# A change to a kernel

A Trainium2 kernel in raw Bass. Each change is traced through the code before it is run; then its result is given, and at the end why.

## The inputs

The reference program's inputs, by name, type and shape:

~~~text
L0_attn_x: float32 [2, 1024, 128]
L0_attn_Wqkv: float32 [128, 384]
L0_attn_Wo: float32 [128, 128]
L0_ffn_sg: float32 [352, 128]
L0_ffn_su: float32 [352, 128]
L0_ffn_sd: float32 [128, 352]
L0_ffn_rg: float32 [7, 352, 128]
L0_ffn_ru: float32 [7, 352, 128]
L0_ffn_rd: float32 [7, 128, 352]
L0_ffn_wr: float32 [7, 128]
L0_ffn_rb: float32 [7]
L1_attn_ln_gamma: float32 [128]
L1_attn_ln_beta: float32 [128]
L1_attn_W_qkv: float32 [384, 128]
L1_attn_b_qkv: float32 [384]
L1_attn_W_out: float32 [128, 128]
L1_attn_b_out: float32 [128]
L1_ffn_wq: float32 [128, 128]
L1_ffn_wk: float32 [128, 128]
L1_ffn_wv: float32 [128, 128]
L1_ffn_wp: float32 [128, 128]
L1_ffn_wo: float32 [128, 128]
L1_ffn_ln1_g: float32 [128]
L1_ffn_ln1_b: float32 [128]
L1_ffn_ln2_g: float32 [128]
L1_ffn_ln2_b: float32 [128]
L1_ffn_sel_w: float32 [128, 32]
L1_ffn_keys: float32 [32, 128, 128]
L1_ffn_values: float32 [32, 128, 128]
~~~

## The kernel

This version passes the check below. Parts that the changes do not touch are left out, as marked.

~~~python
from contextlib import ExitStack, contextmanager
import numpy as np
import concourse.bass as bass
from concourse import mybir
from concourse.alu_op_type import AluOpType as ALU
F32 = mybir.dt.float32
F32R = mybir.dt.float32r
BF16 = mybir.dt.bfloat16
ACT = mybir.ActivationFunctionType
AX = mybir.AxisListType
P = 128
NB, L = 2, 1024
H, DH = 16, 8
NH = NB * H
TT = NB * L // P
GT, GW = 4, 512
# ... lines 17 to 19 left out
SCALE = DH ** -0.5
KR = 32
MROW = 24
TERMS = 3
Q_PARTS, K_PARTS = (0, 0, 1), (0, 1, 0)
VC = 32
NE0, FI = 8, 352
FCH = [(0, 128), (128, 128), (256, 96)]
NE1 = 32
SLOTS = 4
def tables():
    t = np.arange(L, dtype=np.float32)
    inv = (1.0 / 10000.0 ** (np.arange(0, DH, 2, dtype=np.float32) / DH)).astype(np.float32)
    ang = (t[:, None] * inv[None, :]).astype(np.float32)
    ang = np.tile(np.concatenate([ang, ang], 1), (1, H)).T.astype(np.float64)
    sign = np.where(np.arange(P) % DH < DH // 2, -1.0, 1.0)[:, None]
# ... lines 36 to 41 left out
class Steps:
    def __init__(self, eng, sem):
        self.eng, self.sem, self.base, self.k, self.i, self.per = eng, sem, 0, 0, None, 0
    def now(self):
        return self.base + self.k if self.i is None else self.base + self.i * self.per + self.k
    def __call__(self, ins):
        ins.then_inc(self.sem, 1)
        self.k += 1
    def settle(self):
        self.eng.wait_ge(self.sem, self.now())
# ... lines 52 to 59 left out
def two_layers(nc, A, out):
    with ExitStack() as ctx:
        def sb(name, shape, dt=F32):
            return ctx.enter_context(nc.sbuf_tensor(name, shape, dt))
        def two(name, shape):
            with nc.sbuf_tensor(name + "_r", shape, F32R) as rounded:
                pass
            return sb(name, shape), rounded
        def sem(name):
            return ctx.enter_context(nc.semaphore(name))
        PS = ctx.enter_context(nc.psum_tensor("PS", [P, 8, GW], F32))
        def bank(b, dt=F32):
            return PS[:, b, :] if dt == F32 else PS[:, b, :].bitcast(dt)
# ... lines 73 to 78 left out
        X = sb("X", [P, TT, P])
        SRC = sb("SRC", [P, TT, P])
        XT = sb("XT", [P, TT * P])
        ident = sb("ident", [P, P])
        w_qkv = sb("w_qkv", [P, 3, 5 * P])
        w_out = sb("w_out", [P, 3, P])
        rope, rope_r = two("rope", [P, 2, L])
        rel = sb("rel", [P, 2, L])
        cols = sb("cols", [P, 8])
        rows = sb("rows", [P, 3, P])
        w_rt0 = sb("w_rt0", [P, 8])
        w_rt1 = sb("w_rt1", [P, NE1])
        Qs, Qs_r = two("Qs", [P, SLOTS, L])
        Ks, Ks_r = two("Ks", [P, SLOTS, L])
        Vt, Vt_r = two("Vt", [P, NH, QT, DH])
        Va = sb("Va", [P, SLOTS, QT, VC])
        M = sb("M", [P, SLOTS, QT])
        MT = sb("MT", [QT, SLOTS, P], F32R)
        PR, PR_r = two("PR", [P, 4, L])
        Ob = sb("Ob", [P, 2, 256])
        Ws, Ws_r = two("Ws", [KR, SLOTS, 2 * P])
        Ah = sb("Ah", [P, 2, L], F32R)
        Al = sb("Al", [P, 2, L], F32R)
        Eh = sb("Eh", [P, L], F32R)
        El = sb("El", [P, L], F32R)
        BIG, BIG_r = two("BIG", [P, 2 * QT * 4 * P])
        wp32 = BIG[:, 0:2 * P]
        Ahs = [Ah[:, 0, :], Ah[:, 1, :], BIG_r[:, 0:L], BIG_r[:, 2 * L:3 * L]]
        Als = [Al[:, 0, :], Al[:, 1, :], BIG_r[:, L:2 * L], BIG_r[:, 3 * L:4 * L]]
        wpp = BIG_r[:, 1024:1024 + 4 * P].rearrange("p (j f) -> p j f", j=2)
        st = sb("st", [P, GT, 6])
        mv = sb("mv", [P, GT, 2])
        sd = sb("sd", [P, 2, GT])
        xn = sb("xn", [P, GT, P])
        xTs = sb("xTs", [P, GW])
        qk = sb("qk", [P, 2, GW])
# ... lines 115 to 121 stand in the diff
        lg, lg2 = (BIG[:, k * 1024:k * 1024 + TT * (NE1 + 8)].rearrange("p (t x) -> p t x", t=TT) for k in range(2))
        gate = BIG[:, 2048:2048 + TT * NE1].rearrange("p (t x) -> p t x", t=TT)
        GTs = BIG[0:NE1, 4096:4096 + TT * P]
        m8 = sb("m8", [P, TT, 8])
        rp = sb("rp", [P, TT, 8])
        sm = sb("sm", [P, 2, TT])
        nil = sb("nil", [P, 1])
        gb = [Qs[:].rearrange("p s t -> p (s t)")[:, k * TT * P:(k + 1) * TT * P] for k in range(2)] + \
            [Ks[:].rearrange("p s t -> p (s t)")[:, TT * P:2 * TT * P]]
        wg = Ks[:].rearrange("p s t -> p (s t)")[:, 0:4 * FI].rearrange("p (s a f) -> p s a f", s=2, a=2)
        wd = Ks[:].rearrange("p s t -> p (s t)")[:, 4 * FI:4 * FI + 6 * P].rearrange("p (s c f) -> p s c f", s=2, c=3)
        h0 = BIG[:, 0:3 * GW].rearrange("p (c t) -> p c t", c=3)
        h0p = BIG_r[:, 3 * GW:15 * GW].rearrange("p (r a c t) -> p r a c t", r=2, a=2, c=3)
        sg = SRC[:].rearrange("p t d -> p (t d)")[:, 0:3 * GW].rearrange("p (c t) -> p c t", c=3)
        xw = rt
        xwp = [t[:].rearrange("p (a t) -> p a t", a=2) for t in (Eh, El)]
        wgp = [t.rearrange("p (r k f) -> p r k f", r=2, k=2) for t in (
            PR_r[:, 2:4, :].rearrange("p a t -> p (a t)")[:, 0:4 * FI],
            Vt_r[:].rearrange("p n k d -> p (n k d)")[:, 0:4 * FI])]
        wdp = rope_r[:].rearrange("p a t -> p (a t)")[:, 0:12 * P]\
            .rearrange("p (a r c f) -> p a r c f", a=2, r=2, c=3)
        we = Ks[:].rearrange("p s t -> p (s t)")[:, 0:4 * P].rearrange("p (s a f) -> p s a f", s=2, a=2)
        XTh, XTl = (t[:].rearrange("p a t -> p (a t)") for t in (Ah, Al))
        wsp = PR_r[:, 2:4, :].rearrange("p a (s k r f) -> p (a s) k r f", s=2, k=2, r=2)
        hf, hhi, hlo = (t[:, 4 * k * GW:4 * (k + 1) * GW].rearrange("p (a t) -> p a t", a=4)
                        for k, t in enumerate((BIG, BIG_r, BIG_r)))
        acc = PR[:].rearrange("p a (b t) -> p (a b) t", b=2)[:, 0:NG, :]
        x_in = [sem(f"x_in{g}") for g in range(NG)]
        w_in, rope_in, c_in = map(sem, "w_in rope_in c_in".split())
        stage = {e: sem(f"stage_{e}") for e in ("sp", "act", "pool", "pe", "dve")}
        own_dve, own_pool, own_act = sem("own_dve"), sem("own_pool"), sem("own_act")
        rs_in, rs_ok, rs_out, src_ok, xadd_ok = map(sem, "rs_in rs_ok rs_out src_ok xadd_ok".split())
        at_in = [sem(f"at_in{s}") for s in range(2)]
        atn_ok, wo_ok, var_ok, sd_ok, xn_ok, xT_ok, xs_ok, xs_used = map(
            sem, "atn_ok wo_ok var_ok sd_ok xn_ok xT_ok xs_ok xs_used".split())
        proj_ok, split_k, stq_out, stk_out, v_ok, xres = map(
            sem, "proj_ok split_k stq_out stk_out v_ok xres".split())
        qin_ok = sem("qin_ok")
        kin_ok, split_q, lgt_ok, ex_in, ex_ok, gate_ok, gtp_ok, gt_ok = map(
            sem, "kin_ok split_q lgt_ok ex_in ex_ok gate_ok gtp_ok gt_ok".split())
        w_out_ok = sem("w_out_ok")
        wp_in, table_in, table_split, wsplit = map(sem, "wp_in table_in table_split wsplit".split())
        qk_in = [sem(f"qk_in{s}") for s in range(SLOTS)]
        m_in = [sem(f"m_in{s}") for s in range(SLOTS)]
        o_out = [sem(f"o_out{s}") for s in range(2)]
        v_ready, s_done, max_done, mt_done, mt_copied = map(
            sem, "v_ready s_done max_done mt_done mt_copied".split())
        st_done, exp_done, pv_done, o_copied = map(
            sem, "st_done exp_done pv_done o_copied".split())
        pad_in, khi_ok, qhi_ok = map(sem, "pad_in khi_ok qhi_ok".split())
        ws_in = [sem(f"ws_in{s}") for s in range(SLOTS)]
        prep_ps, prep_mul, prep_add, prep_hi, prep_split = map(
            sem, "prep_ps prep_mul prep_add prep_hi prep_split".split())
        ew_in = [sem(f"ew_in{s}") for s in range(2)]
        gb_in = [sem(f"gb_in{s}") for s in range(3)]
        gt_ok_a, gt_out, hlo_ok_d = map(sem, "gt_ok_a gt_out hlo_ok_d".split())
        acc_zero = sem("acc_zero")
        g_ps, u_ps, xw_ok, sg_ok, h_ok, dn_ok, acc_ok = map(
            sem, "g_ps u_ps xw_ok sg_ok h_ok dn_ok acc_ok".split())
        whi_ok = sem("whi_ok")
        w0_ok, xhi_ok, xlo_ok, hi_ok, lo_ok = map(sem, "w0_ok xhi_ok xlo_ok hi_ok lo_ok".split())
        key_ps, hf_ok, hhi_ok, hlo_ok, wsp_ok, val_ok = map(
            sem, "key_ps hf_ok hhi_ok hlo_ok wsp_ok val_ok".split())
        y_out = sem("y_out")
        block = ctx.enter_context(nc.Block())
        N_CONST = 7
        def meet(eng, me, k):
            if k not in MEETINGS:
                return
            k = MEETINGS.index(k) + 1
# ... lines 192 to 207 left out
        def _(e):
# ... lines 209 to 213 left out
                    e.dma_start(ident[:], A["ident"]).then_inc(w_in, 16)
                    e.dma_start(w_qkv[:, 0, :], A["w_qkv"][:, 0, :]).then_inc(w_in, 16)
            e.dma_start(rope[:], A["rope"]).then_inc(rope_in, 16)
            for d, src, w in ((q_stack, 0, L), (k_stack, 1, L), (w_stack, 0, 2 * P)):
                e.dma_start(d[:, MROW:KR, :], A["pad"][src:src + 1, :, 0:w].broadcast_to([NH, KR - MROW, w]))\
                    .then_inc(pad_in, 16)
            loads = [(w_qkv[:, 1:3, :], A["w_qkv"][:, 1:3, :]), (w_out[:], A["w_out"]), (cols[:], A["cols"]),
                     (rows[:], A["rows"]), (rel[:], A["rel"][:, 1:3, :]), (w_rt0[:], A["w_rt0"]), (w_rt1[:], A["w_rt1"])]
            for dst, src in loads:
                e.dma_start(dst, src).then_inc(c_in, 16)
            assert len(loads) == N_CONST
            def q_out(a, g):
                b, half = g // 2, g % 2
                if a == 0:
                    e.wait_ge(split_q, g + 1)
                else:
# ... lines 230 to 236 stand in the diff
                    e.wait_ge(split_k, g + 1)
                else:
# ... lines 239 to 245 stand in the diff
            def sums_out(k, b):
                e.wait_ge(rs_ok, NB * k + b + 1)
                e.dma_start(r_dram[b].rearrange("h g (a q) -> (h g) a q", a=2), rs[:, b, :]).then_inc(rs_out, 16)
                e.wait_ge(rs_out, 16 * (NB * k + b + 1))
            def attention_in(k, b, half):
                u = 4 * k + 2 * b + half
                e.wait_ge(atn_ok, max(0, u - 1))
                heads = o_dram[H * b:H * b + H]
                for n in range(2):
                    g, q = 2 * half + n, slice(n * 256, (n + 1) * 256)
                    e.dma_start(atu[:, half, 0, q], heads[:, g, 0:DH, :]).then_inc(at_in[half], 16)
                    e.dma_start(atu[:, half, 1, q], r_dram[b, :, g, :].unsqueeze(1).broadcast_to([H, DH, 256]))\
                        .then_inc(at_in[half], 16)
            def load_qk(n, s):
                for to, of in ((Qs_r, q_stack), (Ks_r, k_stack)):
                    for r in range(4):
# ... lines 262 to 266 left out
            def attention(a):
# ... lines 268 to 297 left out
                for half in range(2):
                    attention_in(a, 0, half)
# ... lines 300 to 311 left out
            def gates_out(k):
                for g in range(NG):
# ... lines 314 to 317 left out
                    e.dma_start(g_dram[:, g * GW:(g + 1) * GW], GTs[:, g * GW:(g + 1) * GW]).then_inc(gt_out, 16)
# ... lines 319 to 336 left out
            QKV = [0, 2, 3]
            def front(f):
# ... lines 339 to 341 left out
                if f == 3:
                    e.dma_start(PR[:, 3, :], A["rel"][:, 0, :]).then_inc(table_in, 16)
                    e.wait_ge(wsplit, 1)
                    for b in range(NB):
                        for c in range(TERMS):
                            e.dma_start(w_stack[b * H:(b + 1) * H, c * DH:(c + 1) * DH, :],
                                        wpp[:, K_PARTS[c], :].bitcast(F32)).then_inc(w_out_ok, 16)
                if f in (1, 4):
                    for s in range(2):
                        load_expert(f // 4, s, s)
                if k is not None:
                    sums_out(k, 1)
                for g in range(NG):
                    if k is not None and g < 2:
                        attention_in(k, 1, g)
                    if f not in QKV:
                        continue
                    a = QKV.index(f)
                    if g == 2:
                        e.wait_ge(stq_out, 16 * TERMS * (4 * a + 2))
                        e.wait_ge(stk_out, 16 * TERMS * (4 * a + 2))
                        e.wait_ge(pad_in, 16 * 3)
                        if f == 3:
                            e.wait_ge(w_out_ok, 16 * 6)
                            load_rel(0, 0)
                        else:
                            load_qk(0, 0)
                    q_out(a, g)
                    k_out(a, g)
                    if g == 2:
                        for n in range(1, 3):
                            if f == 3:
                                load_rel(n, n)
                            else:
                                load_qk(n, n)
                if f in QKV:
                    e.wait_ge(stq_out, 16 * 12 * (QKV.index(f) + 1))
                    e.wait_ge(stk_out, 16 * 12 * (QKV.index(f) + 1))
            def attention1():
                e.dma_start(wp32, A["wpT"]).then_inc(wp_in, 16)
                attention(1)
            plan = [lambda: front(0), lambda: attention(0), lambda: front(1), lambda: experts(0), lambda: front(2),
                    attention1, lambda: front(3), lambda: attention(2), lambda: front(4), lambda: experts(1)]
            for k, run in enumerate(plan):
                run()
                meet(e, "sp", k + 1)
            o_t = out.rearrange("(t p) d -> p t d", p=P)
            for g in range(NG):
                e.wait_ge(xres, 4 + g + 1)
                e.dma_start(o_t[:, GT * g:GT * g + GT, :], X[:, GT * g:GT * g + GT, :]).then_inc(y_out, 16)
            e.wait_ge(y_out, 16 * NG)
        @block.tensor
        def _(e):
            start(e, "pe")
            e.wait_ge(w_in, 16 * 2)
            def products_read(n):
                e.wait_ge(qin_ok, n)
                e.wait_ge(kin_ok, n)
                e.wait_ge(v_ok, n)
            def transpose(dst, src):
                return e.transpose(dst, src, ident[:])
            def front(f):
                a = {1: 0, 3: 1, 4: 2}.get(f)
                a2 = {0: 0, 2: 1, 3: 2}.get(f)
# ... lines 406 to 421 left out
                for g in range(NG):
# ... lines 423 to 430 left out
                    if a2 is not None:
                        products_read(4 * a2 + g)
                        for w, bk in ((2, 3), (3, 4), (0, 1), (1, 2)):
                            if f == 0 or w % 2 == 0:
                                e.matmul(bank(bk), w_qkv[:, a2, w * P:(w + 1) * P], xTs[:], start=True, stop=True)\
                                    .then_inc(proj_ok, 1)
                        for t in range(GT):
                            m = e.matmul(PS[:, 5, t * P:(t + 1) * P], xTs[:, t * P:(t + 1) * P],
                                         w_qkv[:, a2, 4 * P:5 * P], start=True, stop=True)
                        m.then_inc(proj_ok, 1)
# ... lines 441 to 446 left out
                if a2 is None:
# ... lines 448 to 450 left out
            def attention(a):
                HB = NH * a
                def scores(n, s, qt):
                    e.wait_ge(max_done, 8 * (HB + n) + qt + 1)
                    for kh in range(2):
                        rows_ = slice((2 + kh) * KR, (3 + kh) * KR)
                        m = e.matmul(bank(2 + 2 * (qt % 2) + kh), Qs_r[rows_, s, qt * P:(qt + 1) * P],
                                     Ks_r[rows_, s, kh * GW:(kh + 1) * GW], start=True, stop=True)
# ... lines 459 to 463 left out
                def turned(n, s, x):
# ... lines 465 to 472 left out
                    e.matmul(bank(RING[(x if x < 4 else x + 1) % 3]), Ks_r[rows_, s, kt * P:(kt + 1) * P],
                             Qs_r[rows_, s, qh * GW:(qh + 1) * GW], start=True, stop=True).then_inc(st_done, 1)
# ... lines 475 to 525 left out
            def relative_attention():
                HB = 2 * NH
                def prep(n, s, p, block):
# ... lines 529 to 534 left out
                    e.matmul(bank(7), Ws_r[:, s, (p % 2) * P:(p % 2 + 1) * P],
                             Qs_r[0:KR, s, (p // 2) * GW:(p // 2 + 1) * GW], start=True, stop=True)\
                        .then_inc(prep_ps, 1)
                def stack_scores(n, s, qt, bk=2):
                    e.wait_ge(max_done, 2 + 8 * (HB + n) + qt - (2 if isinstance(n, int) and n < 2 else 0))
                    for kh in range(2):
                        rows_ = slice((2 + kh) * KR, (3 + kh) * KR)
                        e.matmul(bank(bk + kh), Qs_r[rows_, s, qt * P:(qt + 1) * P],
                                 Ks_r[rows_, s, kh * GW:(kh + 1) * GW], start=True, stop=False)
                def scores(n, s, qt, bk=2):
                    if qt % 4 == 0:
                        e.wait_ge(prep_split, 2 * n + qt // 4 + 1)
                    for kh in range(2):
                        m = e.matmul(bank(bk + kh), Ahs[s][:, qt * P:(qt + 1) * P], Eh[:, kh * GW:(kh + 1) * GW],
                                     start=False, stop=True)
                    m.then_inc(s_done, 1)
                def stack_turned(n, s, kt):
                    for qh in range(2):
                        e.wait_ge(exp_done, 2 + 16 * (HB + n) + 2 * (kt - 2) + qh + 1)
                        rows_ = slice(qh * KR, (qh + 1) * KR)
                        e.matmul(bank(TURN[kt % 2][qh]), Ks_r[rows_, s, kt * P:(kt + 1) * P],
                                 Qs_r[rows_, s, qh * GW:(qh + 1) * GW], start=True, stop=False)
                def turned(n, s, kt):
                    for qh in range(2):
                        for k, (a_part, e_part) in enumerate(((Ahs, El), (Als, Eh), (Ahs, Eh))):
                            m = e.matmul(bank(TURN[kt % 2][qh]), e_part[:, kt * P:(kt + 1) * P],
                                         a_part[s][:, qh * GW:(qh + 1) * GW], start=False, stop=(k == 2))
# ... lines 562 to 600 left out
                for n in range(2):
                    for half in range(2):
                        for p in range(2 * half, 2 * half + 2):
# ... lines 604 to 606 left out
                        for qt in range(4 * half, 4 * half + 4):
# ... lines 608 to 618 left out
            def zero_acc(k):
                e.wait_ge(acc_zero, k + 1)
                for b in range(4, 8):
                    e.matmul(bank(b), acc[:, 0, 0:P], acc[:, 0, :], start=True, stop=True, skip_group_check=True)
# ... lines 623 to 627 left out
            def experts0():
                zero_acc(0)
                x_parts = (XTh, XTl)
                def down(v, par, tg, c):
                    lo, w = FCH[c]
                    e.wait_ge(lo_ok, 3 * v + c + 1)
                    m = three(bank(4 + tg), [wdp[0:w, par, r, c, :] for r in range(2)],
# ... lines 635 to 637 left out
                def up(place, par, tg, c, k):
                    lo, w = FCH[c]
                    h = [xwp[r][:, tg % 2, :] for r in range(2)] if k else \
                        [x_parts[r][:, tg * GW:(tg + 1) * GW] for r in range(2)]
                    three(PS[0:w, (6 * tg + place) % 4, :], [wgp[par][:, r, k, lo:lo + w] for r in range(2)], h, True)\
# ... lines 643 to 678 left out
            def experts1():
                zero_acc(1)
                def values(s, tg):
                    three(bank(4 + tg), [wsp[:, s, 1, r, :] for r in range(2)], (hhi[:, tg, :], hlo[:, tg, :]), False)\
# ... lines 683 to 688 left out
                def unit(i, s, tg):
# ... lines 690 to 699 left out
                    cols_ = slice(tg * GW, (tg + 1) * GW)
                    three(bank(tg), [wsp[:, s, 0, r, :] for r in range(2)],
# ... lines 702 to 731 left out
        def _(e):
# ... lines 733 to 738 left out
            def layernorm(src, dst, before, done):
# ... lines 740 to 751 left out
                for t in range(GT):
                    ins = e.tensor_scalar(dst[:, t, :], src[:, t, :], mv[:, t, 0:1], sd[:, 1, t:t + 1],
                                          ALU.subtract, ALU.mult)
# ... lines 755 to 758 left out
            def front(f):
                a = {1: 0, 3: 1, 4: 2}.get(f)
                a2 = {0: 0, 2: 1, 3: 2}.get(f)
                def heads_in(g):
                    if a is None or g >= NG:
                        return
                    half = g % 2
                    e.wait_ge(at_in[half], 16 * 4 * (2 * a + g // 2 + 1))
                    e.tensor_tensor(atn[:, half, :], atu[:, half, 0, :], atu[:, half, 1, :], ALU.mult)\
# ... lines 768 to 795 left out
                for g in range(NG):
# ... lines 797 to 799 left out
                    if a2 is not None:
                        project(f, a2, g)
                if a2 is None:
                    route(f)
            def project(f, a2, g):
                b, half = g // 2, g % 2
                pr = 5 * g if f == 0 else 20 + 12 * (a2 - 1) + 3 * g
                tok = slice(half * GW, (half + 1) * GW)
                k_in = kin[g % 2]
                if f == 0:
                    e.wait_ge(split_k, 4 * a2 + max(0, g - 1))
                    e.wait_ge(rope_in, 16)
                    e.wait_ge(proj_ok, pr + 2)
                    own(e.tensor_tensor(rt[:, 0, :], bank(3), rope[:, 0, tok], ALU.mult))
                    own(e.tensor_tensor(rt[:, 1, :], bank(4), rope[:, 1, tok], ALU.mult))
                    own.settle()
                    e.tensor_tensor(k_in, rt[:, 0, :], rt[:, 1, :], ALU.add).then_inc(kin_ok, 1)
                    e.wait_ge(kin_ok, 4 * a2 + g + 1)
                    e.wait_ge(proj_ok, pr + 4)
                    e.wait_ge(split_q, g)
                    own(e.tensor_tensor(rt[:, 0, :], bank(1), rope[:, 0, tok], ALU.mult))
                    own(e.tensor_tensor(rt[:, 1, :], bank(2), rope[:, 1, tok], ALU.mult))
                    own.settle()
                    e.tensor_tensor(qk[:, 0, :], rt[:, 0, :], rt[:, 1, :], ALU.add).then_inc(qin_ok, 1)
                if f == 2:
                    e.wait_ge(proj_ok, pr + 3)
                    for t in range(GT):
                        m = e.tensor_tensor(Vt[:, H * b:H * b + H, half * GT + t, :],
                                            PS[:, 5, t * P:(t + 1) * P].rearrange("p (h d) -> p h d", h=H),
                                            rows[:, 0, :].rearrange("p (h d) -> p h d", h=H), ALU.add)
                        if t < GT - 1:
                            own(m)
# ... lines 832 to 844 stand in the diff
                        e.scalar_tensor_tensor(lo, bank(1), SCALE, hi, ALU.mult, ALU.subtract).then_inc(qin_ok, 1)
                own.settle()
                if g + 1 == NG:
                    e.wait_ge(v_ok, 4 * (a2 + 1))
            def route(f):
                m = f == 4
                ne, top = (NE1, 4) if m else (NE0 - 1, 2)
                own(e.memset(lg[:], -1.0))
                own(e.memset(rp[:], -1.0))
                own(e.memset(gate[:], 0.0))
                own.settle()
                own(e.memset(gate[:, :, 0:1], 1.0))
                own.settle()
                e.wait_ge(lgt_ok, NG * (1 + m))
                ps = PS[:, 7, :].rearrange("p (t x) -> p t x", t=TT)[:, :, 0:ne]
                val = lg[:, :, 0:ne]
                def each(v, k=ne):
                    return v.unsqueeze(2).broadcast_to([P, TT, k])
                if not m:
# ... lines 864 to 868 left out
                    e.tensor_tensor(val, lg2[:, :, 0:ne], each(sm[:, 0, :]), ALU.subtract).then_inc(ex_in, 1)
# ... lines 870 to 893 left out
                own(e.tensor_tensor(g0, val, lg2[:, :, 0:ne], ALU.subtract))
# ... lines 895 to 903 left out
                for g in range(0, NG, 2):
                    e.wait_ge(gtp_ok, NG * m + g + 1)
                    e.tensor_copy(GTs[:, g * GW:(g + 1) * GW], PS[0:NE1, g, :]).then_inc(gt_ok, 1)
# ... lines 907 to 921 left out
            def relative_attention():
                HB = 2 * NH
                def prep(n, s, p):
                    e.wait_ge(prep_ps, 4 * n + p + 1)
                    e.wait_ge(prep_add, 2 * n + p // 2)
                    e.tensor_tensor(tA[:, p % 2, :], bank(7), rel[:, p % 2, (p // 2) * GW:(p // 2 + 1) * GW],
# ... lines 928 to 940 left out
                for n in range(2):
                    for half in range(2):
                        for p in range(2 * half, 2 * half + 2):
                            prep(n + 1, n + 1, p)
                        for qt in range(4 * half, 4 * half + 4):
# ... lines 946 to 954 left out
            def experts0():
                zero_acc()
                def weights(x, par):
                    e.wait_ge(whi_ok, x + 1)
                    own(e.tensor_tensor(wgp[par][:, 1], wg[:, par], wgp[par][:, 0].bitcast(F32), ALU.subtract))
                    e.tensor_tensor(wdp[:, par, 1], wd[:, par], wdp[:, par, 0].bitcast(F32), ALU.subtract)\
                        .then_inc(w0_ok, 1)
                def gated(v, x, par, tg, k):
# ... lines 963 to 965 left out
                    e.tensor_tensor(xw[:, tg % 2, :], XT[:, tg * GW:(tg + 1) * GW], gb[par][:, tg * GW:(tg + 1) * GW],
                                    ALU.mult).then_inc(xw_ok, 1)
                def unit(x, par, tg, k, last):
# ... lines 969 to 974 left out
                    for c, (lo, w) in enumerate(FCH):
# ... lines 976 to 992 left out
            def experts1():
                e.memset(acc[:, 0, :], 0.0).then_inc(acc_zero, 1)
                def low(x, tg):
                    e.wait_ge(hhi_ok, NG * x + tg + 1)
                    e.tensor_tensor(hlo[:, tg, :], bank(tg), hhi[:, tg, :].bitcast(F32), ALU.subtract)\
                        .then_inc(hlo_ok_d, 1)
                def unit(x, tg):
                    slot, load = (x % 3, 4 + x // 3 + 1) if x % 3 < 2 else (2, x // 3 + 1)
                    gate_ = gb[slot][:, tg * GW:(tg + 1) * GW]
# ... lines 1002 to 1004 left out
                    if tg < 2:
                        if x > 0:
                            e.wait_ge(hlo_ok, 2 * (x - 1) + tg + 1)
                        e.scalar_tensor_tensor(hf[:, tg, :], bank(tg), 0.0, gate_, ALU.max, ALU.mult).then_inc(hf_ok, 1)
                    else:
                        e.scalar_tensor_tensor(bank(tg), bank(tg), 0.0, gate_, ALU.max, ALU.mult).then_inc(hf_ok, 1)
# ... lines 1011 to 1018 left out
            def back(k):
                e.wait_ge([dn_ok, val_ok][k], NG * [NE0, NE1][k])
                for g in range(NG):
                    e.tensor_copy(acc[:, g, :], bank(4 + g)).then_inc(acc_ok, 1)
            def back_in(k, g):
                e.wait_ge(wo_ok, [4, 16][k] + g + 1)
                xg = X[:, GT * g:GT * g + GT, :].rearrange("p t d -> p (t d)")
                e.tensor_tensor(xg, xg, bank(BACK[g]), ALU.add).then_inc(xres, 1)
                e.wait_ge(xres, 4 * k + g + 1)
# ... lines 1028 to 1030 left out
            def front3():
# ... lines 1032 to 1034 left out
                e.tensor_tensor(wpp[:, 1, :], wp32, wpp[:, 0, :].bitcast(F32), ALU.subtract).then_inc(wsplit, 1)
                front(3)
            plan = [lambda: front(0), lambda: attention(0), lambda: front(1), experts0, front2,
                    lambda: attention(1), front3, relative_attention, lambda: front(4), experts1]
            for k, run in enumerate(plan):
                run()
                meet(e, "dve", k + 1)
            back(1)
            for g in range(NG):
                back_in(1, g)
        @block.scalar
        def _(e):
            start(e, "act")
            norms = [0]
            def front(f):
                a2 = {0: 0, 2: 1, 3: 2}.get(f)
                def projected(g):
                    if a2 is None or g < 0:
                        return
                    b, half = g // 2, g % 2
# ... lines 1055 to 1078 stand in the diff
                                     .rearrange("p h t d -> p t h d"),
                                     PS[:, 5, :].rearrange("p (t h d) -> p t h d", t=GT, h=H), ACT.Copy)\
                            .then_inc(v_ok, 1)
                for g in range(NG):
                    for k in range(2 if f in (2, 3) else 1):
                        norms[0] += 1
                        e.wait_ge(var_ok, norms[0])
                        e.activation(sd[:, 0, :], sd[:, 0, :], ACT.Sqrt).then_inc(sd_ok, 1)
                    projected(g - 1)
                    e.wait_ge(xT_ok, 4 * f + g + 1)
                    if f >= 1:
                        e.wait_ge(xs_used, [0, 0, 4, 4, 4][f] + (g if f in (1, 4) else 0))
                    if f < 2:
                        e.activation(xTs[:], bank(0), ACT.Copy).then_inc(xs_ok, 1)
                    else:
                        c = {2: 0, 3: 4, 4: 6}[f]
                        e.activation(xTs[:], bank(0), ACT.Identity, scale=cols[:, c:c + 1],
                                     bias=cols[:, c + 1:c + 2]).then_inc(xs_ok, 1)
                projected(NG - 1)
                if f == 1:
                    e.wait_ge(ex_in, 1)
                    e.activation(lg[:, :, 0:NE0 - 1], lg[:, :, 0:NE0 - 1], ACT.Exp).then_inc(ex_ok, 1)
                if f == 4:
                    e.wait_ge(ex_in, 2)
                    e.activation(lg[:, :, 0:NE1], PS[:, 7, :].rearrange("p (t x) -> p t x", t=TT), ACT.Exp, scale=-1.0)\
                        .then_inc(ex_ok, 1)
                if f in (1, 4):
                    for g in range(1, NG, 2):
                        e.wait_ge(gtp_ok, NG * (f // 4) + g + 1)
                        e.activation(GTs[:, g * GW:(g + 1) * GW], PS[0:NE1, g, :], ACT.Copy).then_inc(gt_ok_a, 1)
                    e.wait_ge(gt_ok_a, 2 * (f // 4) + 2)
            def attention(a):
                HB = NH * a
                def evacuate(n, s, pairs):
                    e.wait_ge(pv_done, 4 + 8 * (HB + n + 1))
                    e.wait_ge(o_out[s % 2], 1 + 16 * (16 * a + pairs))
                    e.activation(Ob[:, s % 2, :], PS[:, 6, 0:256], ACT.Copy).then_inc(o_copied, 1)
                def max_copy(n, s):
                    e.wait_ge(mt_done, HB + n + 1)
                    e.activation(MT[:, s, :], PS[0:QT, RING[1], 0:P], ACT.Copy).then_inc(mt_copied, 1)
                def position(n, s, pairs, first=False, rows_next=True):
                    for x in range(16):
                        kt, qh = x // 2, x % 2
                        if x == 4:
                            if not first:
                                evacuate(n - 1, (s - 1) % SLOTS, pairs)
                            if rows_next:
                                max_copy(n + 1, (s + 1) % SLOTS)
                        e.wait_ge(st_done, 1 + 16 * (HB + n) + x + 1)
                        if qh == 0:
                            e.wait_ge(pv_done, 8 * (HB + n) + kt + 1)
# ... lines 1130 to 1135 stand in the diff
                    for s in range(1, SLOTS + 1):
                        position(SLOTS * i + s, s % SLOTS, 2 * i + (s - 1) // 2)
                for s in range(1, SLOTS):
                    position(NH - SLOTS + s, s, NH // 2 - 2 + (s - 1) // 2, rows_next=s < 3)
                evacuate(NH - 1, 3, NH // 2 - 1)
            def relative_attention():
                HB = 2 * NH
                def evacuate(n, s, pairs):
                    e.wait_ge(pv_done, 4 + 8 * (HB + n + 1))
                    e.wait_ge(o_out[s % 2], 1 + 16 * (16 * 2 + pairs))
                    e.activation(Ob[:, s % 2, :], PS[:, 6, 0:256], ACT.Copy).then_inc(o_copied, 1)
                def max_copy(n, s):
                    e.wait_ge(mt_done, HB + n + 1)
                    e.activation(MT[:, s, :], PS[0:QT, 7, 0:P], ACT.Copy).then_inc(mt_copied, 1)
                def high(n, s, h):
                    e.wait_ge(prep_add, 2 * n + h + 1)
                    e.activation(Ahs[s][:, h * GW:(h + 1) * GW], At[:, h, :], ACT.Copy).then_inc(prep_hi, 1)
                def position(n, s, pairs, first=False, prepare=True, rows_next=True):
                    for kt in range(QT):
                        for qh in range(2):
                            e.wait_ge(st_done, 1 + 16 * (HB + n) + 2 * kt + qh + 1)
                            if qh == 0:
                                e.wait_ge(pv_done, 8 * (HB + n) + kt + 1)
                            e.activation(PR[:, kt % 4, qh * GW:(qh + 1) * GW], bank(TURN[kt % 2][qh]), ACT.Exp)\
                                .then_inc(exp_done, 1)
                        if kt == 0 and not first:
                            evacuate(n - 1, (s - 1) % SLOTS, pairs)
                        if kt == 1 and rows_next:
# ... lines 1164 to 1169 stand in the diff
                high(2, 2, 0)
                max_copy(0, 0)
                high(2, 2, 1)
                position(0, 0, 0, first=True)
                with e.Fori(0, NH // SLOTS - 1) as i:
                    for s in range(1, SLOTS + 1):
                        position(SLOTS * i + s, s % SLOTS, 2 * i + (s - 1) // 2)
                for s in range(1, SLOTS):
                    position(NH - SLOTS + s, s, NH // 2 - 2 + (s - 1) // 2, prepare=False, rows_next=s < 3)
                evacuate(NH - 1, 3, NH // 2 - 1)
            def experts0():
                def high(v, tg, c):
                    w = FCH[c][1]
                    e.wait_ge(h_ok, 3 * v + c + 1)
                    e.wait_ge(dn_ok, count(v - 1))
                    e.activation(h0p[0:w, 0, tg % 2, c, :], h0[0:w, c, :], ACT.Copy).then_inc(hi_ok, 1)
                def high_x(v, tg):
                    e.wait_ge(xw_ok, v + 1)
                    e.wait_ge(u_ps, count(3 * v - 3))
                    e.activation(xwp[0][:, tg % 2, :], xw[:, tg % 2, :], ACT.Copy).then_inc(xhi_ok, 1)
                def weights(x, par, k):
                    e.wait_ge(ew_in[par], 32 * (k + 1))
                    e.wait_ge(dn_ok, count(NG * (x - 1)))
                    e.activation(wgp[par][:, 0], wg[:, par], ACT.Copy)
                    e.activation(wdp[:, par, 0], wd[:, par], ACT.Copy).then_inc(whi_ok, 1)
# ... lines 1195 to 1223 left out
            def experts1():
                def high(v, tg):
# ... lines 1226 to 1228 left out
                    e.activation(hhi[:, tg, :], hf[:, tg, :] if tg < 2 else bank(tg), ACT.Copy).then_inc(hhi_ok, 1)
                def weights(x, s, k):
# ... lines 1231 to 1233 left out
                    e.activation(wsp[:, s, :, 0, :], we[:, s % 2], ACT.Copy).then_inc(whi_ok, 1)
# ... lines 1235 to 1257 left out
        def _(e):
# ... lines 1259 to 1262 left out
            own(e.memset(Va[:, :, :, DH:DH + 1], 1.0))
# ... lines 1264 to 1269 left out
            def front(f):
                def residual(g):
                    if f not in (2, 3) or g >= NG:
                        return
                    xg = X[:, GT * g:GT * g + GT, :]
                    e.wait_ge(src_ok, 4 * (f - 2) + g + 1)
                    ins = e.tensor_tensor(xg, xg, SRC[:, GT * g:GT * g + GT, :], ALU.add)
                    if f == 2:
                        own(ins)
                        own.settle()
                        ins = e.tensor_tensor(xg, xg, rows[:, 1, :].unsqueeze(1).broadcast_to([P, GT, P]), ALU.add)
                    ins.then_inc(xadd_ok, 1)
                if f == 3:
                    e.wait_ge(table_in, 16)
                    own(copy(Eh[:], PR[:, 3, :]))
                    own.settle()
                    e.tensor_tensor(El[:], PR[:, 3, :], Eh[:].bitcast(F32), ALU.subtract).then_inc(table_split, 1)
                residual(0)
                for g in range(NG):
# ... lines 1289 to 1298 stand in the diff
                        cols_ = slice(g * GW, (g + 1) * GW)
                        if f == 1:
                            own(copy(XT[:, cols_], xTs[:]))
                        own(copy(XTh[:, cols_], xTs[:]))
                        own.settle()
                        e.tensor_tensor(XTl[:, cols_], xTs[:], XTh[:, cols_].bitcast(F32), ALU.subtract)\
                            .then_inc(xs_used, 1)
                if f in (1, 4):
                    e.wait_ge(xs_used, [4, 8][f == 4])
            def value_slot(n, s, ready):
                copy(Va[:, s, :, 0:DH], Vt[:, bass.ds(n, 1), :, :].rearrange("p n k d -> p (n k) d"))\
                    .then_inc(ready, 1)
            def attention(a):
                HB = NH * a
                e.wait_ge(v_ok, 4 * a + 4)
                for n in range(SLOTS):
                    value_slot(n, n, v_ready)
# ... lines 1316 to 1320 left out
            def relative_attention():
                HB = 2 * NH
                def add(n, s, h):
# ... lines 1324 to 1326 left out
                    e.tensor_tensor(Als[s][:, h * GW:(h + 1) * GW], At[:, h, :],
                                    Ahs[s][:, h * GW:(h + 1) * GW].bitcast(F32), ALU.subtract).then_inc(prep_split, 1)
                e.wait_ge(v_ok, 12)
# ... lines 1330 to 1343 left out
            def experts0():
                def low(v, tg, c):
                    w = FCH[c][1]
                    e.wait_ge(hi_ok, 3 * v + c + 1)
                    e.tensor_tensor(h0p[0:w, 1, tg % 2, c, :], h0[0:w, c, :], h0p[0:w, 0, tg % 2, c, :].bitcast(F32),
                                    ALU.subtract).then_inc(lo_ok, 1)
                def low_x(v, tg):
                    e.wait_ge(xhi_ok, v + 1)
                    e.tensor_tensor(xwp[1][:, tg % 2, :], xw[:, tg % 2, :], xwp[0][:, tg % 2, :].bitcast(F32),
                                    ALU.subtract).then_inc(xlo_ok, 1)
# ... lines 1354 to 1371 left out
            def experts1():
                def weights(x, s):
                    e.wait_ge(whi_ok, NE0 + x + 1)
                    e.tensor_tensor(wsp[:, s, :, 1, :], we[:, s % 2], wsp[:, s, :, 0, :].bitcast(F32), ALU.subtract)\
                        .then_inc(wsp_ok, 1)
                def expert(x, s, last=False):
                    for tg in range(2):
                        e.wait_ge(hhi_ok, NG * x + tg + 1)
                        e.tensor_tensor(hlo[:, tg, :], hf[:, tg, :], hhi[:, tg, :].bitcast(F32), ALU.subtract)\
# ... lines 1381 to 1395 left out
SHAPES = {
    "x": ([TT * P, P], F32), "ident": ([P, P], F32), "w_qkv": ([P, 3, 5 * P], F32),
    "rope": ([P, 2, L], F32), "w_out": ([P, 3, P], F32), "cols": ([P, 8], F32), "rows": ([P, 3, P], F32),
# ... lines 1399 to 1402 left out
def layout(i):
    i = {k: np.asarray(v) for k, v in i.items()}
    half = DH // 2
    swap = np.arange(P).reshape(H, 2, half)[:, ::-1].reshape(-1)
# ... lines 1407 to 1416 left out
    cols = np.stack([i["L1_attn_ln_gamma"], i["L1_attn_ln_beta"], b1[0:P], b1[P:2 * P],
# ... lines 1418 to 1428 left out
    for c, (lo, w) in enumerate(FCH):
        dn[:, 0:w, c, :] = down[:, :, lo:lo + w].transpose(0, 2, 1)
# ... lines 1431 to 1436 left out
    return {
        "x": i["L0_attn_x"].reshape(TT * P, P), "ident": np.eye(P, dtype=np.float32),
        "w_qkv": w_qkv, "rope": rope, "w_out": w_out, "cols": cols, "rows": rows, "rel": rel, "w_rt0": w_rt0,
# ... lines 1440 to 1456 left out
~~~

## The check

Each version is built for the chip and then run in the instruction-level simulator with its race detector on. The run must end, and the outputs must be finite and agree with the reference within bounds. A version can fail by a data race, a semaphore race, a deadlock, NaN or inf, wrong values, a read of memory that it has not written, or a refusal by the build. The simulator fills memory that was never written with NaN and refuses most reads of bytes that still belong to an earlier tile.

## Change 1, to the kernel above

~~~diff
--- before.py
+++ after.py
@@ -115,7 +115,7 @@
         rt = sb("rt", [P, 2, GW])
         At, tA = qk, rt
         kin = [qk[:, 1, :], PR[:, 2, 0:GW]]
-        hl = sb("hl", [P, 2, 2, GW], F32R)
+        hls = [sb("hl", [P, 2, 2, GW], F32R), PR_r[:, 0:2, :].rearrange("p a (b t) -> p a b t", b=2)]
         rs = sb("rs", [P, NB, P])
         atu = rope[:].rearrange("p a (b t) -> p a b t", b=2)
         atn = sb("atn", [P, 2, GW])
@@ -230,7 +230,7 @@
                     e.wait_ge(qin_ok, 4 * a + g + 1)
                 d = q_stack[b * H:(b + 1) * H, :, half * GW:(half + 1) * GW]
                 for c in range(TERMS):
-                    e.dma_start(d[:, c * DH:(c + 1) * DH, :], hl[:, 0, Q_PARTS[c], :].bitcast(F32)).then_inc(stq_out, 16)
+                    e.dma_start(d[:, c * DH:(c + 1) * DH, :], hls[g % 2][:, 0, Q_PARTS[c], :].bitcast(F32)).then_inc(stq_out, 16)
             def k_out(a, g):
                 b, half = g // 2, g % 2
                 if a == 0:
@@ -239,7 +239,7 @@
                     e.wait_ge(kin_ok, 4 * a + g + 1)
                 d = k_stack[b * H:(b + 1) * H, :, half * GW:(half + 1) * GW]
                 for c in range(TERMS):
-                    e.dma_start(d[:, c * DH:(c + 1) * DH, :], hl[:, 1, K_PARTS[c], :].bitcast(F32)).then_inc(stk_out, 16)
+                    e.dma_start(d[:, c * DH:(c + 1) * DH, :], hls[g % 2][:, 1, K_PARTS[c], :].bitcast(F32)).then_inc(stk_out, 16)
             def sums_in(k, b):
                 e.dma_start(rs[:, b, :], o_dram[H * b:H * b + H, :, DH, :]
                             .rearrange("h g (a q) -> (h g) a q", a=2)).then_inc(rs_in, 16)
@@ -832,13 +832,13 @@
                     m.then_inc(v_ok, 1)
                 if f > 0:
                     e.wait_ge(khi_ok, 4 * a2 + g + 1)
-                    hi, lo = hl[:, 1, 0, :].bitcast(F32), hl[:, 1, 1, :]
+                    hi, lo = hls[g % 2][:, 1, 0, :].bitcast(F32), hls[g % 2][:, 1, 1, :]
                     if f == 2:
                         e.scalar_tensor_tensor(lo, bank(3), cols[:, 3:4], hi, ALU.add, ALU.subtract).then_inc(kin_ok, 1)
                     else:
                         e.tensor_tensor(lo, bank(3), hi, ALU.subtract).then_inc(kin_ok, 1)
                     e.wait_ge(qhi_ok, 4 * a2 + g + 1)
-                    hi, lo = hl[:, 0, 0, :].bitcast(F32), hl[:, 0, 1, :]
+                    hi, lo = hls[g % 2][:, 0, 0, :].bitcast(F32), hls[g % 2][:, 0, 1, :]
                     if f == 2:
                         e.scalar_tensor_tensor(lo, bank(1), cols[:, 2:3], hi, ALU.add, ALU.subtract).then_inc(qin_ok, 1)
                     else:
@@ -1055,24 +1055,24 @@
                     pr = 5 * g if f == 0 else 20 + 12 * (a2 - 1) + 3 * g
                     if f == 0:
                         e.wait_ge(kin_ok, g + 1)
-                        e.wait_ge(stk_out, 16 * TERMS * g)
-                        e.activation(hl[:, 1, 0, :], kin[half], ACT.Copy).then_inc(khi_ok, 1)
+                        e.wait_ge(stk_out, 16 * TERMS * max(0, g - 1))
+                        e.activation(hls[g % 2][:, 1, 0, :], kin[half], ACT.Copy).then_inc(khi_ok, 1)
                         e.wait_ge(qin_ok, g + 1)
-                        e.wait_ge(stq_out, 16 * TERMS * g)
-                        e.activation(hl[:, 0, 0, :], qk[:, 0, :], ACT.Copy).then_inc(qhi_ok, 1)
+                        e.wait_ge(stq_out, 16 * TERMS * max(0, g - 1))
+                        e.activation(hls[g % 2][:, 0, 0, :], qk[:, 0, :], ACT.Copy).then_inc(qhi_ok, 1)
                     else:
                         e.wait_ge(proj_ok, pr + 1)
-                        e.wait_ge(stk_out, 16 * TERMS * (4 * a2 + g))
+                        e.wait_ge(stk_out, 16 * TERMS * (4 * a2 + max(0, g - 1)))
                         if f == 2:
-                            e.activation(hl[:, 1, 0, :], bank(3), ACT.Identity, bias=cols[:, 3:4]).then_inc(khi_ok, 1)
+                            e.activation(hls[g % 2][:, 1, 0, :], bank(3), ACT.Identity, bias=cols[:, 3:4]).then_inc(khi_ok, 1)
                         else:
-                            e.activation(hl[:, 1, 0, :], bank(3), ACT.Copy).then_inc(khi_ok, 1)
+                            e.activation(hls[g % 2][:, 1, 0, :], bank(3), ACT.Copy).then_inc(khi_ok, 1)
                         e.wait_ge(proj_ok, pr + 2)
-                        e.wait_ge(stq_out, 16 * TERMS * (4 * a2 + g))
+                        e.wait_ge(stq_out, 16 * TERMS * (4 * a2 + max(0, g - 1)))
                         if f == 2:
-                            e.activation(hl[:, 0, 0, :], bank(1), ACT.Identity, bias=cols[:, 2:3]).then_inc(qhi_ok, 1)
+                            e.activation(hls[g % 2][:, 0, 0, :], bank(1), ACT.Identity, bias=cols[:, 2:3]).then_inc(qhi_ok, 1)
                         else:
-                            e.activation(hl[:, 0, 0, :], bank(1), ACT.Copy, scale=SCALE).then_inc(qhi_ok, 1)
+                            e.activation(hls[g % 2][:, 0, 0, :], bank(1), ACT.Copy, scale=SCALE).then_inc(qhi_ok, 1)
                     if f != 2:
                         e.wait_ge(proj_ok, pr + (5 if f == 0 else 3))
                         e.activation(Vt[:, H * b:H * b + H, half * GT:half * GT + GT, :]
@@ -1130,6 +1130,8 @@
                         e.activation(PR[:, kt % 4, qh * GW:(qh + 1) * GW], bank(RING[(x if x < 4 else x + 1) % 3]),
                                      ACT.Exp, scale=SCALE).then_inc(exp_done, 1)
                 e.wait_ge(c_in, 16 * N_CONST)
+                e.wait_ge(stq_out, 16 * 12 * (a + 1))
+                e.wait_ge(stk_out, 16 * 12 * (a + 1))
                 max_copy(0, 0)
                 position(0, 0, 0, first=True)
                 with e.Fori(0, NH // SLOTS - 1) as i:
@@ -1164,6 +1166,8 @@
                             max_copy(n + 1, (s + 1) % SLOTS)
                         if prepare and kt in (4, 6):
                             high(n + 3, (s + 3) % SLOTS, kt // 2 - 2)
+                e.wait_ge(stq_out, 16 * 12 * 3)
+                e.wait_ge(stk_out, 16 * 12 * 3)
                 for n in range(2):
                     for h in range(2):
                         high(n, n, h)
@@ -1289,10 +1293,10 @@
                     residual(g + 1)
                     if f == 0:
                         e.wait_ge(khi_ok, g + 1)
-                        e.tensor_tensor(hl[:, 1, 1, :], kin[g % 2], hl[:, 1, 0, :].bitcast(F32), ALU.subtract)\
+                        e.tensor_tensor(hls[g % 2][:, 1, 1, :], kin[g % 2], hls[g % 2][:, 1, 0, :].bitcast(F32), ALU.subtract)\
                             .then_inc(split_k, 1)
                         e.wait_ge(qhi_ok, g + 1)
-                        e.tensor_tensor(hl[:, 0, 1, :], qk[:, 0, :], hl[:, 0, 0, :].bitcast(F32), ALU.subtract)\
+                        e.tensor_tensor(hls[g % 2][:, 0, 1, :], qk[:, 0, :], hls[g % 2][:, 0, 0, :].bitcast(F32), ALU.subtract)\
                             .then_inc(split_q, 1)
                     elif f in (1, 4):
                         e.wait_ge(xs_ok, 4 * f + g + 1)
~~~

### Trace

1. The hunks, in order.
 - `hl` becomes the list `hls`: the old tensor, plus a second one, `PR_r[:, 0:2, :]` seen as [P, 2, 2, GW].
 - SP `q_out` and `k_out`: the sources become `hls[g % 2]`. The destinations and `stq_out`/`stk_out` are the same.
 - DVE `project`, f > 0: `hi`/`lo` come from `hls[g % 2]`. Banks 1 and 3 are as before.
 - ACT `projected`: the same indexing, and its waits on `stk_out`/`stq_out` drop from g groups to `max(0, g - 1)` groups.
 - ACT `attention` and `relative_attention`: two added waits each, on 16 * 12 * (a + 1) and 16 * 12 * 3.
 - Pool `front`, f == 0: the split is indexed by `hls[g % 2]`.

2. Shape and legality. `PR` is [P, 4, L] with L = 1024. `PR_r[:, 0:2, :]` with `"p a (b t) -> p a b t", b=2` gives [P, 2, 2, 512], the shape of `hl`. `PR_r` is made in the line `PR, PR_r = two("PR", [P, 4, L])`, which stands before `hls`. Both list members are F32R, the engines writing them are ACT, DVE and Pool in SBUF, and no new tensor is allocated. There is no growth and no new kind of operand.

3. First reads of the new buffer. In f == 0, g = 1, ACT writes `hls[1][:, 1, 0]` and increments `khi_ok`. Pool waits `khi_ok` >= 2 and writes `hls[1][:, 1, 1]`, then increments `split_k`. SP `k_out(0, 1)` waits `split_k` >= 2 and reads both parts. The q half does the same with `qhi_ok` and `split_q`. In f > 0, DVE writes the low part after `khi_ok` and increments `kin_ok`, which SP awaits as 4a + g + 1. Each part is written before it is read.

4. Does the alias overlap other users of `PR` inside a front? `kin[1]` is `PR[:, 2, 0:GW]`, and the table of f == 3 goes to `PR[:, 3, :]`; neither lies in slots 0 and 1. The low halves of attention's exponentials do: ACT writes `PR[:, kt % 4, ...]`. After front(0) and front(2), the new `e.wait_ge(stq_out, 16 * 12 * (a + 1))` and its `stk_out` twin stand before the first `position`. One front issues 4 groups × 3 DMAs × 16 = 192 = 16 * 12 on each semaphore. So those waits ask for the full total of all issued DMAs, 192 and 384, and `relative_attention` asks for 576. They close the reuse and cannot hang, since SP's DMAs wait on front signals only.

5. Entering front(3): PE reads `PR` in attention(1). ACT's write to `hls[1]` at g = 1 follows a wait on `proj_ok`, whose matmul PE issues after attention(1). The Trainium skill's TensorE page states that matmuls start and complete in program order, so those reads are over.

6. Entering front(2): `acc` is the whole of `PR[:, 0:2, :]`, and `back` fills it with `e.tensor_copy(acc[:, g, :], bank(4 + g))`. Could ACT's g = 1 write land on `acc[:, 2]` or `acc[:, 3]` before PE has read them? PE's reads for this phase are in left-out lines, so whether they all precede the group loop is not visible. This point stays open.

7. Now the reduced waits. Take front(0) for k.
 - g = 0: wait 0; writes `hls[0]`.
 - g = 1: `16 * TERMS * max(0, 0)` = 0; writes `hls[1]`.
 - g = 2: wait `stk_out` >= 48; writes `hls[0]` again.
 - g = 3: wait >= 96; writes `hls[1]` again.
The intent at g = 2 is that group 0's three DMAs (48 increments) have landed.

8. Which DMAs can be in flight at that wait? SP runs `q_out(0, 0)`, `k_out(0, 0)`, `q_out(0, 1)`, `k_out(0, 1)` and only then, at g == 2, waits `stk_out` >= 16 * 3 * 2 = 96. `k_out(0, 1)` waits just for `split_k` >= 2. That comes from Pool after `khi_ok` >= 2, which comes from ACT at g = 1, where the wait is now 0. Nothing in that chain asks that group 0's DMAs be complete. So six DMAs on `stk_out` can be in flight together, with 96 increments to come.

9. Was it so before? The old wait at g = 1 was `16 * TERMS * g` = 48, ahead of `khi_ok` 2, hence ahead of group 1's issue. Each group was complete before the next was issued, so 48 had one meaning. The change removes that order.

10. Is a count of 48 then a proof that group 0 is done? The Trainium skill's DMA page says a DMA runs on up to 16 engines that finish independently, that completion is not FIFO per issuing engine, and that two DMAs in flight on one semaphore let a later one's early increments fill the count of an earlier one. Here group 1's increments can supply part of the 48 while a DMA of group 0 still reads `hls[0][:, 1, :]`. The wait at g = 2 can be met by different sets of increments.

11. Could another line order it? ACT at g = 2 also waits `kin_ok` >= 3, which DVE sends after `split_k` >= max(0, 1) = 1: that speaks of Pool's split, not of the DMAs. SP's 96 wait holds SP, and ACT does not wait on anything SP signals after it. No printed line closes this. `stq_out` has the same pattern.

12. Other trips. At g = 3 the wait of 96 meets group 2's increments possibly too, but SP issues group 2 only after its own wait for 96, so 96 is then unambiguous. In f = 2, g = 2 waits 16 * 3 * 5 = 240 with base 192: groups 0 and 1 again make up 96 unordered increments. So the fault is met at g = 2 in front(0) and again in front(2).

13. Weighing. The consequence is an ambiguous wait, followed by ACT's overwrite of a source that a DMA may still read. The same omission can be seen as a data race, and step 6 leaves a second possible one later. The semaphore ambiguity exists on every schedule of the code and is met first, at the g = 2 wait in front(0). The forecast is a semaphore race on `stk_out`/`stq_out`, with a data race on `hls[0]` the next likeliest report.

Verdict before the run: it fails with a semaphore race (chance of passing: 9 in 100).

### Result

The version failed with a semaphore race.

~~~text
SemaphoreRace: Activation (I-9057) waits for semaphore $133 stk_out >= 48, which can be met by SP (I-76) (incremented it to 16), SP (I-77) (incremented it to 32), SP (I-78) (incremented it to 48) and also by SP (I-84) (incremented it to 64), SP (I-85) (incremented it to 80), SP (I-86) (incremented it to 96): on hardware the wait may pass after either.
~~~

## Trying a fix

Steps 8 and 10 found this. Activation's `stk_out >= 48` is its g = 2 wait; SP's I-76 to I-78 are group 0, and I-84 to I-86 group 1. SP must await the previous groups before issuing the next, in `k_out` and likewise `q_out`, which keeps both buffers.

~~~diff
--- before.py
+++ after.py
@@ -229,4 +229,5 @@
                 else:
                     e.wait_ge(qin_ok, 4 * a + g + 1)
+                e.wait_ge(stq_out, 16 * TERMS * (4 * a + g))
                 d = q_stack[b * H:(b + 1) * H, :, half * GW:(half + 1) * GW]
                 for c in range(TERMS):
@@ -238,4 +239,5 @@
                 else:
                     e.wait_ge(kin_ok, 4 * a + g + 1)
+                e.wait_ge(stk_out, 16 * TERMS * (4 * a + g))
                 d = k_stack[b * H:(b + 1) * H, :, half * GW:(half + 1) * GW]
                 for c in range(TERMS):
~~~

Group 1's increments now follow SP's wait for 48, so they come after all the increments that Activation's wait counts; later groups and fronts repeat this at 48 per group. SP waits only for DMAs it already issued, so no new cycle arises. Activation may still fill the other buffer meanwhile. The remaining risk is step 6: in front(2) `hls[1]` covers `acc`, and PE's reads of it may come too late. That keeps the chance moderate. Chance of passing: 62 in 100.

The patched version passed the check.

The run confirms that SP's waits remove the ambiguous count and that step 6's aliasing of `acc` raised no report; it was not run on a chip. The patch cures the fault with more order than needed. Only the new waits at g = 1 remove it: those at g = 0 and g = 2 repeat waits that SP already makes, and those at g = 3, for group 2, protect no count. On each semaphore group 1's stores no longer overlap group 0's, though group 1's q stores may still overlap group 0's k stores. ACT can still fill one buffer during the other's stores. The forecast's doubt about `acc` rested on left-out lines. No run tested the `q_out` line alone.

## Why change 1 failed

The deciding rule is in the Trainium skill's DMA page: completion is not FIFO, and two DMAs in flight on one semaphore can fill each other's count. An increment outside the counted ones is safe once it is ordered after them, or after the wait itself. Before the change, ACT's g = 1 waits gave that order; now SP's waits do.

A chip could be harmed by the failing version: ACT may overwrite `hls[0]` while group 0's DMA still reads it (not run).

The trace in hindsight. Steps 8 to 10 decided it and hold. The `stq_out` twin follows from the same code, though the message names only `stk_out`. Step 6 asks about the wrong slots for ACT: its g = 1 writes land on `acc[:, 2]` (k) and `acc[:, 0]` (q), while `acc[:, 3]` and `acc[:, 1]` take DVE's low parts. The step also rests on left-out lines; the patched version leaves that aliasing of `acc` and `hls[1]` alone and passed, which closes the point, for the checker only. The data race on `hls[0]` in step 13 is the consequence of the same wait, and the patched version does not have it.

To carry over. When one staging buffer becomes two and a DMA-completion wait is loosened by one group, check whether the next group's DMAs can now be in flight on the same semaphore before the wait has passed; if so, and if nothing orders their issue after the earlier group's completion, the count no longer names a group. Either give each buffer its own semaphore, or order the next group's issue after the earlier group's completion or after the wait itself. The issuing engine's own wait gives such an order, and so does a chain of signals from another engine that waited, as before the change.
